# A change to a kernel

A Trainium2 kernel in raw Bass for eight cores. Each change is traced through the code before it is run; then its result is given, and at the end why.

## The inputs

From the reference program:

~~~python
kernel_name = 'mk_macaron_d1_jaxref_1024_383fa0'
~~~

The reference program's inputs, by name, type and shape, before any split over the cores:

~~~text
L0_attn_tokens: float32 [8, 2048, 1024]
L0_attn_Wq: float32 [1024, 1024]
L0_attn_bq: float32 [1024]
L0_attn_Wk: float32 [1024, 1024]
L0_attn_bk: float32 [1024]
L0_attn_Wv: float32 [1024, 1024]
L0_attn_bv: float32 [1024]
L0_attn_Wo: float32 [1024, 1024]
L0_attn_bo: float32 [1024]
L0_attn_dist_scale: float32 []
L0_attn_W1: float32 [1024, 4096]
L0_attn_b1: float32 [4096]
L0_attn_W2: float32 [4096, 1024]
L0_attn_b2: float32 [1024]
L0_attn_ln1_g: float32 [1024]
L0_attn_ln1_b: float32 [1024]
L0_attn_ln2_g: float32 [1024]
L0_attn_ln2_b: float32 [1024]
L0_ffn_Ws1: float32 [1024, 512]
L0_ffn_Ws2: float32 [512, 1024]
L0_ffn_W1: float32 [8, 1024, 512]
L0_ffn_W2: float32 [8, 512, 1024]
L0_ffn_Wr: float32 [1024, 8]
~~~

## The kernel

This version passes the check below. Parts that the changes do not touch are left out, as marked.

~~~python
import contextlib
import itertools
import numpy as np
import concourse.bass as bass
import concourse.mybir as mybir
from concourse.bass_utils import run_bass_kernel_spmd
F32 = mybir.dt.float32
BF16 = mybir.dt.bfloat16
I32 = mybir.dt.int32
AF = mybir.ActivationFunctionType
ALU = mybir.AluOpType
AX = mybir.AxisListType
T = 2048
D = 1024
NDC = 8
NE = 8
FE = 512
FF = 4096
NT = 16
WIDE = 3968
LN_EPS = 1e-5
VCOLS = 2048 + 15 * 1536
def vbase(uc):
    return 2048 + 1536 * (uc - 1) if uc else 0
def piece(w, r, c):
    return w[1024 * r:1024 * r + 1024, 512 * c:512 * c + 512].rearrange("(c p) f -> p c f", p=128)
def as8(a):
    return a.rearrange("p (c f) -> p c f", c=8)
class Seg:
    def __init__(self, tag):
        self.tag = tag
        self.steps = []
        self.ctr = {}
    def on(self, eng, fn, wait=(), inc=True):
        tok = None
        name = None
        if inc:
            name = self.tag + "_" + eng
            self.ctr[name] = self.ctr.get(name, 0) + 1
            tok = (name, self.ctr[name])
        self.steps.append((eng, fn, tuple(w for w in wait if w), (name, 1) if inc else None))
        return tok
    def dma(self, eng, sem, out, in_, wait=(), slow=False, transpose=False):
        name = self.tag + "_q" + sem
        prev = self.ctr.get(name, 0)
        self.ctr[name] = prev + 16
        w = [x for x in wait if x] + ([(name, prev)] if prev else [])
        if transpose:
            fn = lambda e: e.dma_start_transpose(out, in_)
        else:
            fn = lambda e: e.dma_start(out, in_, allow_slow_non_contiguous=slow)
        self.steps.append((eng, fn, tuple(w), (name, 16)))
        return (name, prev + 16)
    def all_tokens(self):
        return [(n, v) for n, v in self.ctr.items() if v > 0]
    def play(self, eng_name, eng, sems, seen):
        for (e, fn, waits, inc) in self.steps:
            if e != eng_name:
                continue
            for (s, v) in waits:
                if seen.get(s, 0) < v:
                    eng.wait_ge(sems[s], v)
                    seen[s] = v
            ins = fn(eng)
            if inc is not None:
                ins.then_inc(sems[inc[0]], inc[1])
class Kern:
    def __init__(self):
        self.nc = bass.Bass("TRN2", target_bir_lowering=False)
    def declare(self):
        nc = self.nc
        def din(name, shape, dtype=F32):
            return nc.dram_tensor(name, shape, dtype, kind="ExternalInput").ap()
        def dint(name, shape, dtype):
            return nc.dram_tensor(name, shape, dtype, kind="Internal").ap()
# ... lines 76 to 93 left out
        self.out_d = nc.dram_tensor("out", [T, D], F32, kind="ExternalOutput").ap()
# ... lines 95 to 103 left out
    def buffers(self, es):
        nc = self.nc
        sb = lambda name, shape, dtype: es.enter_context(nc.sbuf_tensor(name, shape, dtype))
# ... lines 107 to 127 left out
        self.PS = es.enter_context(nc.psum_tensor("PS", [128, 4096], F32))
# ... lines 129 to 156 left out
    def bank(self, i):
        return self.PS[:, 512 * i:512 * (i + 1)]
    def slot(self, k):
        return self.RG[:, 4096 * (k % 4):4096 * (k % 4 + 1)]
    def xnT1(self, dc, lo, n):
        return self.KT[:, T * dc + lo:T * dc + lo + n]
    def xnT2(self, dc, lo, n):
        c = 512 * dc + lo % 512
        return self.xnT2q(lo // 512)[:, c:c + n]
    def xnT2q(self, q):
        half = self.H1[:, :] if q < 2 else self.Y[:, :].bitcast(BF16)
        return half[:, 4096 * (q % 2):4096 * (q % 2) + 4096]
    def xnT2tile(self, i):
        return self.xnT2q(i // 4).rearrange("p (c t) -> p c t", c=8)[:, :, 128 * (i % 4):128 * (i % 4) + 128]
    def small(self):
        k = self.rk % 16
        self.rk += 1
        return [self.ring6[:, 6 * k + j:6 * k + j + 1] for j in range(6)]
    def small_mv(self):
        c = self.small()
        k = (self.rk - 1) % 16
        return c, self.ring6[:, 6 * k:6 * k + 2]
    def ln_stats(self, s, src, mv, wait):
        k = self.bk % 2
        self.bk += 1
        b = self.bns[k]
        s.on("vector", lambda e: e.bn_stats(b[:, 0:6], src[:, 0:512]), wait=list(wait) + [self.bns_done[k]])
        yield 0.69
        t = s.on("vector", lambda e: e.bn_stats(b[:, 6:12], src[:, 512:1024]))
        t = s.on("vector", lambda e: e.bn_aggr(mv, b[:, 0:12]), wait=[t])
        self.bns_done[k] = t
        self.t_stats = t
        yield 0.9
    def ln_rs(self, s, mv, rs, tmp, wait):
        t = s.on("scalar", lambda e: e.activation(tmp, mv[:, 1:2], AF.Ln, bias=LN_EPS, scale=1.0),
                 wait=list(wait) + [self.tok_consts])
        return s.on("scalar", lambda e: e.activation(rs, tmp, AF.Exp, bias=0.0, scale=-0.5), wait=[t])
    def ln_nm(self, s, mv, rs, nm, ng, t_rs):
        t = s.on("vector", lambda e: e.tensor_scalar_mul(ng, mv[:, 0:1], -1.0), wait=[self.t_stats])
        return s.on("scalar", lambda e: e.activation(nm, ng, AF.Identity, bias=0.0, scale=rs), wait=[t, t_rs])
    def mm(self, s, out, lhsT, rhs, first, last, wait=(), inc=False):
        return s.on("tensor", lambda e: e.matmul(out, lhsT, rhs, start=first, stop=last,
                                                 skip_group_check=True), wait=wait, inc=inc)
    def router(self, s, wait, k, mid=None):
# ... lines 201 to 205 left out
        def v(fn, w=()):
            last[0] = s.on("vector", fn, wait=[last[0]] + list(w))
            return last[0]
# ... lines 209 to 224 left out
        def table():
            v(lambda e: e.tensor_tensor(PR3, LT3, bc(self.v2), ALU.is_ge))
            v(lambda e: e.tensor_tensor(PR3, PR3, bc(self.rw), ALU.mult))
            v(lambda e: e.tensor_tensor(eq3, eq3, bc(self.rp1), ALU.mult))
            v(lambda e: e.tensor_add(self.PR, self.PR, self.eq1))
        return t, table
    def router_flag(self, s, t, bank_wait, k, ps):
        fm = self.fm[:, k:k + 1]
        tm = self.mm(s, ps[0:1, 0:1], fm, self.ones[:, 0:1], True, True,
                     wait=[t, self.tok_ones] + list(bank_wait), inc=True)
        return s.on("vector", lambda e: e.tensor_copy(self.flag[:, k:k + 1], ps[0:1, 0:1]), wait=[tm])
# ... lines 236 to 286 left out
        def tile_again(i, tmp, ta, st):
            mv = self.mv2[:, 2 * i:2 * i + 2]
            rs = self.rs2[:, i:i + 1]
            nm = self.nm2[:, i:i + 1]
            c = self.small()
            for _ in self.ln_stats(s, tmp, mv, [ta]):
                pass
            t = self.ln_rs(s, mv, rs, c[0], [self.t_stats])
            t = self.ln_nm(s, mv, rs, nm, c[1], t)
            sg = self.SG[:, 0:D]
            tx = s.on("scalar", lambda e: e.activation(sg, tmp, AF.Identity, bias=nm, scale=rs), wait=[t, st])
            return s.dma("sync", "tr", self.xnT2tile(i), sg, wait=[tx], transpose=True)
# ... lines 299 to 313 left out
        def load(lo, hi, eng="sync"):
            for i in range(lo, hi):
                x_tok.append(s.dma(eng, "x%d" % i, xs[i], self.x0_d[128 * i:128 * i + 128, :]))
# ... lines 317 to 354 left out
        def rows_stats(i, mv, c, wait):
            for _ in self.ln_stats(s, xs[i], mv, wait):
                pass
            return s.on("vector", lambda e: e.tensor_scalar_mul(c[1], mv[:, 0:1], -1.0), wait=[self.t_stats])
        def rows_out(i, mv, rs, nm, c, t):
            t = self.ln_rs(s, mv, rs, c[0], [t])
            t = s.on("scalar", lambda e: e.activation(nm, c[1], AF.Identity, bias=0.0, scale=rs), wait=[t])
            k = sk[0] % ns
            sk[0] += 1
            t = s.on("scalar", lambda e: e.activation(stag[k], xs[i], AF.Identity, bias=nm, scale=rs),
                     wait=[t, stag_free[k]])
            return k, t
        def stats1(i):
            c = self.small()
            half1[i] = c, rows_stats(i, self.mv1[:, 2 * i:2 * i + 2], c, [x_tok[i]])
        def apply1(i):
            c, t = half1[i]
            turned[i] = rows_out(i, self.mv1[:, 2 * i:2 * i + 2], c[2], c[3], c, t)
        def turn(i):
            k, t = turned[i]
            bk = 6 + i % 2
            ps = self.bank(bk).bitcast(BF16)
            for dc in range(NDC):
                tm = s.on("tensor", lambda e, dc=dc: e.transpose(
                    ps[:, 128 * dc:128 * dc + 128], stag[k][:, 128 * dc:128 * dc + 128], self.id[:, :]),
                    wait=[t, tid, bank_free[bk]] if dc == 0 else (), inc=dc == 7)
            stag_free[k] = tm
            turned[i] = tm
        def out1(i):
            bk = 6 + i % 2
            dst = self.KT[:, :].rearrange("p (c t) -> p c t", c=8)[:, :, 128 * i:128 * i + 128]
            src = self.bank(bk).bitcast(BF16).rearrange("p (c t) -> p c t", c=8)
            tr1[i] = s.on("vector", lambda e: e.tensor_copy(dst, src), wait=[turned[i]])
            bank_free[bk] = tr1[i]
# ... lines 389 to 410 left out
        def relu(j):
            b, fc = j // 4, j % 4
            bk, tm = ups[j]
            hf = self.AT[:, 2048 * (b % 2) + 512 * fc:2048 * (b % 2) + 512 * fc + 512]
            tr = s.on("scalar", lambda e: e.activation(hf, self.bank(bk), AF.Relu), wait=[tm, hs_free[b % 2]])
            bank_free[bk] = tr
            ups[j] = tr
        def square(j):
            b, fc = j // 4, j % 4
            hf = self.AT[:, 2048 * (b % 2) + 512 * fc:2048 * (b % 2) + 512 * fc + 512]
            th[b] = s.on("vector", lambda e: e.tensor_mul(hf, hf, hf), wait=[ups[j]])
            if fc == 3:
                bank_free[2] = s.on("vector", lambda e: e.tensor_copy(
                    self.LT[:, 32 * b:32 * b + 32], self.bank(2)[:, 0:32]), wait=[logits[b]])
# ... lines 425 to 439 left out
        def stats2(i):
            for dh in range(2):
                bk, tm = downs[i][dh]
                xh = xs[i][:, 512 * dh:512 * dh + 512]
                t = s.on("vector", lambda e, xh=xh, ps=self.bank(bk): e.scalar_tensor_tensor(
                    xh, ps, 0.5, xh, ALU.mult, ALU.add), wait=[tm])
                bank_free[bk] = t
            c = self.small()
            half2[i] = c, rows_stats(i, self.mv2[:, 2 * i:2 * i + 2], c, [t])
            spill[i] = s.dma("sync", "sp%d" % (i % 8), self.x1_d[128 * i:128 * i + 128, :], xs[i], wait=[t])
        def apply2(i):
            c, t = half2[i]
            k, tn = rows_out(i, self.mv2[:, 2 * i:2 * i + 2], self.rs2[:, i:i + 1], self.nm2[:, i:i + 1], c, t)
            tr2[i] = stag_free[k] = s.dma("sync", "tr%d" % k, self.xnT2tile(i), stag[k],
                                          wait=[tn, tdp[0] if i >= 8 else None], transpose=True)
            x_left[i] = [tn, spill[i]]
        def value(j):
            free = []
            a, e = vbase(j), vbase(j) + (2048 if j == 0 else 1536)
            for k in range(8):
                if a < 2048 * k + 2048 and 2048 * k < e:
                    free += x_left[k]
            if e > 16896:
                free += [st["up"]]
            if e > 20992:
                free += [st["down"]]
            return self.v_tile(s, j, free, [self.tok_ring[0], self.tok_ring[1], tr2[j]], bank_free)
        def table():
            ta = s.on("vector", lambda e: e.tensor_scalar_mul(self.ac, self.ac, -0.125), wait=[tds])
            tb = s.on("vector", lambda e: e.tensor_scalar_mul(self.nmb, self.ac, 2047.0), wait=[ta])
            tb = s.on("vector", lambda e: e.tensor_scalar(self.nmb, self.nmb, 0.0, -1.0, ALU.max, ALU.mult), wait=[tb])
            self.tok_bq = s.on("vector", lambda e: e.tensor_scalar_mul(self.bqc, self.bqc, 0.125), wait=[tcol])
            self.tok_bq = s.on("vector", lambda e: e.tensor_copy(self.wr[:, 64:72], self.bvc), wait=[tcol])
            tdp[0] = s.on("scalar", lambda e: e.activation(self.DP[:, :], wide, AF.Exp, bias=self.nmb, scale=self.ac),
                          wait=[tb, ta] + twds)
            self.tok_dp = tdp[0]
            trw = s.on("vector", lambda e: e.tensor_add(self.XT[0:1, :], self.XT[0:1, :], self.GC[0:1, 0:D]),
                       wait=[tr1a, tr1b])
            self.tok_row3 = s.dma("sync", "rc", self.rowc_d, self.XT[0:1, :], wait=[trw])
            self.tok_gc = s.dma("sync", "gc", self.GC.rearrange("p (r d) -> p r d", r=2),
                                self.rows_d[4:6, :].unsqueeze(0).broadcast_to([128, 2, D]), wait=[trw])
        T1, UP, DOWN, ROW2, VAL = 2, 6, 11, 12, 17
        for k in range(16 + VAL):
            v = value(k - VAL) if 0 <= k - VAL else iter(())
            on = lambda lag: 0 <= k - lag < 16
            if on(T1):
                turn(k - T1)
            if on(UP + 1):
                relu(k - UP - 1)
            if on(ROW2):
                stats2(k - ROW2)
            if on(0):
                stats1(k)
            if on(UP + 1):
                square(k - UP - 1)
            if on(T1):
                out1(k - T1)
            if on(1):
                apply1(k - 1)
            if on(UP):
                up((k - UP) // 4, (k - UP) % 4)
            next(v, None)
            if on(ROW2 + 1):
                apply2(k - ROW2 - 1)
            if on(DOWN):
                down(k - DOWN)
            next(v, None)
            if k == 16:
                table()
            if k - ROW2 - 1 == 11:
                self.tok_ring[2] = s.dma("gpsimd", "r2", as8(self.slot(2)), piece(self.Wk_d, 0, 0),
                                         wait=x_left[8] + x_left[9])
            if k - ROW2 - 1 == 15:
                self.tok_ring[3] = s.dma("gpsimd", "r3", as8(self.slot(3)), piece(self.Wq_d, 0, 0),
                                         wait=x_left[10] + x_left[11] + [tr2[15]])
                self.tok_wk1 = s.dma("gpsimd", "wk1", as8(self.HT[:, :]), piece(self.Wk_d, 0, 1),
                                     wait=x_left[12] + x_left[13])
                tflag, table_pr = self.router(s, [bank_free[2]], 0)
                table_pr()
            if k - VAL == 14:
                self.tok_flag1 = bank_free[2] = self.router_flag(s, tflag, [bank_free[2]], 0, self.bank(2))
        self.tok_qz = s.on("gpsimd", lambda e: e.memset(self.QP[:, 0:2048], 0.0), wait=x_left[14] + x_left[15])
        self.tok_gb = s.dma("sync", "gb", self.GB, self.rowc_d.broadcast_to([128, D]),
                            wait=[self.tok_row3] + x_left[15])
        self.tr2 = tr2
        self.spill = spill
        self.stag_free = stag_free
        self.bank_free = bank_free
        self.tok_moe_pe = st["down"]
    def v_tile(self, s, j, free, ready, bank_free):
        lo, step = vbase(j), 256 if j == 0 else 192
        tile = self.VV[:, lo:lo + 8 * step].rearrange("p (q c) -> p q c", c=step)
        to = s.on("gpsimd", lambda e: e.memset(tile[:, :, 64:step - 64], 1.0), wait=free)
        for hh in range(2):
            bk = 6 + hh
            w = self.slot(hh).rearrange("p (c f) -> p c f", c=8)
            for dc in range(NDC):
                tm = self.mm(s, self.bank(bk), self.xnT2(dc, 128 * j, 128), w[:, dc, :], dc == 0, dc == 7,
                             wait=ready + [bank_free[bk]] if dc == 0 else (), inc=dc == 7)
            dst = self.VV[:, lo + 4 * step * hh:lo + 4 * step * hh + 4 * step].rearrange(
                "p (q r c) -> p q r c", q=4, c=64)[:, :, 0:step // 64:step // 64 - 1, :]
            src = self.bank(bk).rearrange("p (q r c) -> p q r c", q=4, r=2)
            t = s.on("scalar", lambda e, dst=dst, src=src: e.activation(dst, src, AF.Identity, bias=0.0, scale=1.0),
                     wait=[tm] + list(free))
            bank_free[bk] = t
            if hh == 0:
                yield
        self.tok_v_pe = tm
        if j == 0:
            for h in range(1, 16):
                o = 256 * (h // 2) + 128 * (h % 2)
                to = s.on("gpsimd", lambda e, h=h, o=o: e.memset(self.VV[0:h, o:o + 128], 0.0),
                          wait=[t, to] if h == 1 else ())
        self.tok_v = [t, to]
    def chunk_list(self):
        out = [("Wq1", None, None)]
        for tb in range(4):
            out += [(("wo", tb, 0), self.wcWo[0], "wo0"), (("wo", tb, 1), self.wcWo[1], "wo1")]
            out += [(("ga", tb), self.rows_d[0:2, :], "ga")]
            for fh in range(2):
                out += [(("w1", tb, fg), self.wcW1[fg], "w1%d" % fg) for fg in range(4 * fh, 4 * fh + 4)]
                out += [(("w2", tb, dh, fq), self.wcW2[dh, fq], "w2%d%d" % (dh, fq))
                        for dh in range(2) for fq in (2 * fh, 2 * fh + 1)]
            out += [(("s1", tb), self.wcS1, "s1"), (("s2", tb), self.wcS2, "s2")]
        return out
    def ring_load(self, s, freed_by):
        if self.ring_next >= len(self.chunks):
            return
        name, src, kind = self.chunks[self.ring_next]
        k = self.ring_next + 4
        self.ring_next += 1
        dst = self.slot(k)
        sem = "r%d" % (k % 4)
        if kind is None:
            tok = s.dma("gpsimd", "rq", as8(dst), piece(self.Wq_d, 0, 1), wait=[freed_by])
        elif kind == "ga":
            tok = s.dma("sync", sem, dst.bitcast(F32).rearrange("p (r d) -> p r d", r=2),
                        src.unsqueeze(0).broadcast_to([128, 2, D]), wait=[freed_by])
        else:
            tok = s.dma("sync", sem, dst, src, wait=[freed_by, self.tok_wc[kind]])
        self.piece[name] = (k, tok)
    def fill_bank(self):
        k = self.fk % len(self.fbanks)
        self.fk += 1
        return self.fbanks[k]
    def w_piece(self, which, p):
        if which == "k":
            src, tok = (self.slot(2), self.tok_ring[2]) if p < 4 else (self.HT[:, :], self.tok_wk1)
        else:
            src, tok = (self.slot(3), self.tok_ring[3]) if p < 4 else (self.slot(4), self.piece["Wq1"][1])
        c = 128 * (p % 4)
        return src.rearrange("p (c f) -> p c f", c=8)[:, :, c:c + 128], tok
    def proj(self, s, which, p, tq):
        w, tokw = self.w_piece(which, p)
        bk = self.fill_bank()
        ps = self.bank(bk)
        tm = None
        for dc in range(NDC):
            tm = self.mm(s, ps, w[:, dc, :], self.xnT2(dc, 512 * tq, 512), dc == 0, dc == 7,
                         wait=[tokw, self.bank_free[bk]] + self.tr2[4 * tq:4 * tq + 4] if dc == 0 else (),
                         inc=dc == 7)
            if dc < 7:
                yield 1
        if which == "k":
            t = s.on("scalar", lambda e: e.activation(
                self.KT[:, T * p + 512 * tq:T * p + 512 * tq + 512], ps, AF.Identity,
                bias=self.bkc[:, p:p + 1], scale=1.0), wait=[tm, self.tok_cols, self.tok_moe_pe])
            self.bank_free[bk] = t
            self.tok_k[p] = t
        elif tq == 0:
            for hh in range(2):
                lo = 64 * hh
                t = s.on("scalar", lambda e, lo=lo, hh=hh: e.activation(
                    self.q_of(p, hh)[lo:lo + 64, :], ps[lo:lo + 64, :], AF.Identity,
                    bias=self.bqc[lo:lo + 64, p:p + 1], scale=0.125),
                    wait=[tm, self.tok_bq, self.tok_qz, self.q_used.get(p - 2)])
            self.bank_free[bk] = t
            self.tok_q[(0, p)] = [t]
        else:
            k = self.qk % 4
            self.qk += 1
            st = self.SG[:, 512 * k:512 * k + 512]
            t = s.on("vector", lambda e: e.tensor_scalar(
                st, ps, 0.125, self.bqc[:, p:p + 1], ALU.mult, ALU.add), wait=[tm, self.tok_bq] + self.qst[k])
            self.bank_free[bk] = t
            self.qst[k] = [s.dma("sync", "qs%d" % k, self.q_d[tq, p], st, wait=[t])]
            self.tok_qd[(tq, p)] = self.qst[k][0]
        if which == "k" and tq == 3 and p == 3:
            self.ring_load(s, tm)
        if which == "q" and tq == 3 and p == 3:
            self.tok_wq0_last = tm
        if which == "q" and tq == 1 and p == 7:
            self.ring_load(s, tm)
        self.tok_xn2_last = tm
        yield 1
    def out_row(self, s):
        tl = s.dma("sync", "ra2", self.XT[0:1, :], self.rows_d[2:3, :], wait=[self.tok_row3])
        toks = []
        for dh in range(2):
            kk, tw = self.piece[("wo", 0, dh)]
            w = self.slot(kk).rearrange("p (c f) -> p c f", c=8)
            bk = self.fill_bank()
            ps = self.bank(bk)
            for p in range(8):
                tm = self.mm(s, ps[0:1, :], self.wr[:, 64 + p:65 + p], w[:, p, :], p == 0, p == 7,
                             wait=[tw, self.bank_free[bk], self.tok_bq] if p == 0 else (), inc=p == 7)
                if p < 7:
                    yield 1
            xh = self.XT[0:1, 512 * dh:512 * dh + 512]
            t = s.on("vector", lambda e, xh=xh, ps=ps: e.tensor_add(xh, ps[0:1, :], xh), wait=[tm, tl])
            self.bank_free[bk] = t
            toks.append(t)
            yield 1
        f = self.XT[0:1, :]
        hi = [self.XT[32 * j:32 * j + 1, 0:512].bitcast(BF16) for j in range(1, 4)]
        td = []
        for j in range(3):
            t = s.on("vector", lambda e, j=j: e.tensor_copy(hi[j], f), wait=toks)
            for dh in range(2):
                td.append(s.dma("sync", "bo%d" % dh, self.bo6[3 * dh + j:3 * dh + j + 1, :],
                                hi[j][:, 512 * dh:512 * dh + 512], wait=[t]))
            if j < 2:
                toks = [s.on("vector", lambda e, j=j: e.tensor_sub(f, f, hi[j]), wait=[t])]
        self.tok_bo6 = td[-2:]
        self.tok_xt_free = td[-2:]
        self.ring_load(s, self.tok_wq0_last)
    def proj_stream(self, s):
        for p in range(1, 8):
            for tq in range(4):
                yield from self.proj(s, "k", p, tq)
            yield from self.proj(s, "q", p, 0)
            if p < 7:
                for tq in range(1, 4):
                    yield from self.proj(s, "q", p - 1, tq)
        yield from self.out_row(s)
        for tq, p in ((2, 6), (3, 6), (2, 7), (3, 7)):
            yield from self.proj(s, "q", p, tq)
        self.put("proj_y", self.tok_xn2_last)
        for p in (6, 7):
            yield from self.proj(s, "q", p, 1)
        self.put("proj")
    def v_weights(self, uc, h):
        o = 256 * (h // 2) + 128 * (h % 2) if uc == 0 else vbase(uc) + 192 * (h // 2) + 64 * (h % 2)
        return self.VV[:, o:o + 128]
    def q_of(self, p, hh):
        return self.QP[:, 1024 * (p % 2) + 512 * hh:1024 * (p % 2) + 512 * hh + 512]
    def unit_scores(self, s, n):
        tb, p, uc = n // 128, (n // 16) % 8, n % 16
        sl = n % 2
        po = self.PS[:, 1024 * sl:1024 * sl + 1024]
        for hh in range(2):
            tm = self.mm(s, po[:, 512 * hh:512 * hh + 512], self.KT[:, T * p + 128 * uc:T * p + 128 * uc + 128],
                         self.q_of(p, hh), True, True,
                         wait=self.slot_free[sl] + [self.tok_k[p]] + self.tok_q[(tb, p)] if hh == 0 else (),
                         inc=hh == 1)
        k = n % 4
        eb = self.EB[:, 1024 * k:1024 * k + 1024]
        te = s.on("scalar", lambda e: e.activation(eb, po, AF.Exp, bias=-12.0, scale=1.0),
                  wait=[tm, self.e_free[k], self.tok_consts])
        self.slot_free[sl] = [te]
        off = 1920 + 512 * tb - 128 * uc
        dp = self.DP[:, off:off + 512].unsqueeze(1).broadcast_to([128, 2, 512])
        eb3 = eb.rearrange("p (h t) -> p h t", h=2)
        self.tok_p[k] = s.on("vector", lambda e: e.tensor_tensor(eb3, eb3, dp, ALU.mult), wait=[te, self.tok_dp])
        if uc < 15:
            return
        g = 8 * tb + p
        self.q_used[g] = tm
        if 8 <= g + 2 < 32:
            tb2, p2 = (g + 2) // 8, (g + 2) % 8
            toks = []
            for hh in range(2):
                lo = 64 * hh
                toks.append(s.dma("sync", "ql%d" % hh, self.q_of(p2, hh)[lo:lo + 64, :],
                                  self.q_d[tb2, p2, lo:lo + 64, :], wait=[tm, self.tok_qd[(tb2, p2)]]))
            self.tok_q[(tb2, p2)] = toks
    def unit_pv(self, s, n):
        tb, p, uc = n // 128, (n // 16) % 8, n % 16
        k = n % 4
        tm = None
        for hh in range(2):
            tm = self.mm(s, self.bank(4 + hh), self.v_weights(uc, 2 * p + hh),
                         self.EB[:, 1024 * k + 512 * hh:1024 * k + 512 * hh + 512], uc == 0, uc == 15,
                         wait=[self.tok_p[k]] + self.tok_v + ([self.bank_free[4], self.bank_free[5]] if uc == 0 else [])
                         if hh == 0 else (), inc=hh == 1)
        self.e_free[k] = tm
        if uc < 15:
            return
        a, b = self.bank(4), self.bank(5)
        RT = self.RT
        s.on("scalar", lambda e: e.activation(RT[0:64, :], a[64:128, :], AF.Ln, bias=1e-30, scale=1.0),
             wait=[tm, self.tok_rtfree])
        t = s.on("scalar", lambda e: e.activation(RT[64:128, :], b[0:64, :], AF.Ln, bias=1e-30, scale=1.0))
        t = s.on("scalar", lambda e: e.activation(RT[:, :], RT[:, :], AF.Exp, bias=0.0, scale=-1.0), wait=[t])
        for hh, ps in ((0, a), (1, b)):
            lo = 64 * hh
            tv = s.on("vector", lambda e, lo=lo, ps=ps: e.tensor_tensor(
                self.AT[lo:lo + 64, 512 * p:512 * p + 512], ps[lo:lo + 64, :], RT[lo:lo + 64, :], ALU.mult),
                wait=[t, self.tok_wo_last])
            self.bank_free[4 + hh] = tv
        self.tok_rtfree = tv
        if p == 7:
            self.put(("at", tb), tv)
    def put(self, key, tok=None):
        self.done[key] = (self.now, tok)
    def need(self, key, lag=0):
        while key not in self.done or self.now < self.done[key][0] + lag * self.lagging:
            yield 0
        return
    def tok(self, key):
        return self.done[key][1]
    def row_stage(self):
        k = self.stk % 2
        self.stk += 1
        return k, self.SG[:, D * k:D * k + D]
    def post_rows(self, s, b):
        if b == 0:
            yield from self.need("proj_y")
            self.y_free = [self.tok("proj_y")] * 4
        Y = [self.Y[:, D * k:D * k + D] for k in range(4)]
        HTt = self.HT[:, :].rearrange("p (c t) -> p c t", c=8)
        gb = self.GB
        for tt in range(4):
            i = 4 * b + tt
            if b:
                yield from self.need(("out", b - 1, tt))
            self.put(("x1", b, tt), s.dma("sync", "y%d" % tt, Y[tt], self.x1_d[128 * i:128 * i + 128, :],
                                          wait=[self.y_free[tt], self.spill[i]]))
        while ("ga", b) not in self.piece:
            yield 0
        ga = self.slot(self.piece[("ga", b)][0]).bitcast(F32)
        tga = self.piece[("ga", b)][1]
        if b == 0:
            yield from self.need("proj")
            self.ht_free = [self.tok_xn2_last]
            self.stag_free = [self.qst[0] + self.qst[1], self.qst[2] + self.qst[3]]
        rss = [None] * 4
        for tt in range(4):
            yield from self.need(("wo", b, tt), 1)
            c, mv = self.small_mv()
            yield from self.ln_stats(s, Y[tt], mv, [self.tok(("wo", b, tt))])
            tst = self.t_stats
            t = s.on("vector", lambda e, tt=tt, mv=mv: e.scalar_tensor_tensor(
                Y[tt], Y[tt], mv[:, 0:1], ga[:, 0:D], ALU.subtract, ALU.mult), wait=[tst, tga])
            yield 1.28
            trs = self.ln_rs(s, mv, c[2], c[3], [tst])
            rss[tt] = c[2]
            yield 0
            k, sg = self.row_stage()
            tx = s.on("vector", lambda e, tt=tt, rs=c[2], sg=sg: e.scalar_tensor_tensor(
                sg, Y[tt], rs, ga[:, D:2 * D], ALU.mult, ALU.add), wait=[trs, t] + self.stag_free[k])
            tr = s.dma("sync", "tr%d" % k, HTt[:, :, 128 * tt:128 * tt + 128], sg,
                       wait=[tx] + self.ht_free, transpose=True)
            self.stag_free[k] = [tr]
            self.put(("xt1", b, tt), tr)
            yield 1.28
        tga_last = tx
        for tt in range(4):
            t = s.on("vector", lambda e, tt=tt: e.scalar_tensor_tensor(
                Y[tt], Y[tt], rss[tt], gb, ALU.mult, ALU.add), wait=[tx, self.tok_gb])
            yield 1.28
        self.ring_load(s, tga_last)
        self.put(("fin", b), t)
        gc = self.GC
        XT = [self.XT[:, :]] * 4
        txs = [None] * 4
        if b < 3:
            txs[0] = self.x1_again(s, b, 0, XT[0], self.tok_xt_free)
        else:
            XT = [self.KT[:, 2 * D * k:2 * D * k + 2 * D].bitcast(F32) for k in range(4)]
            for tt in range(4):
                t = self.x1_again(s, b, tt, XT[tt], [self.q_used[31]])
                txs[tt] = s.on("vector", lambda e, x=XT[tt]: e.tensor_add(x, x, gc[:, D:2 * D]),
                               wait=[t, self.tok_gc])
                yield 1.22
        late = None
        for tt in range(5):
            if tt < 4:
                yield from self.need(("y", b, tt), 1)
                c, mv = self.small_mv()
                yield from self.ln_stats(s, Y[tt], mv, [self.tok(("y", b, tt))])
                t = s.on("vector", lambda e, tt=tt, mv=mv: e.scalar_tensor_tensor(
                    Y[tt], Y[tt], mv[:, 0:1], gc[:, 0:D], ALU.subtract, ALU.mult), wait=[self.t_stats, self.tok_gc])
                yield 1.28
                trs = self.ln_rs(s, mv, c[2], c[3], [self.t_stats])
            if late is not None:
                self.ln3_out(s, b, HTt, *late)
            if tt == 4:
                break
            if b < 3:
                txs[tt] = s.on("vector", lambda e, x=XT[tt]: e.tensor_add(x, x, gc[:, D:2 * D]),
                               wait=[txs[tt], self.tok_gc])
                yield 1.22
            t = s.on("vector", lambda e, tt=tt, rs=c[2]: e.scalar_tensor_tensor(
                Y[tt], Y[tt], rs, XT[tt], ALU.mult, ALU.add), wait=[trs, t, txs[tt]])
            if b == 3:
                pass
            elif tt < 3:
                txs[tt + 1] = self.x1_again(s, b, tt + 1, XT[0], [t])
            else:
                self.tok_xt_free = [t]
            yield 1.28
            c, mv = self.small_mv()
            yield from self.ln_stats(s, Y[tt], mv, [t])
            t = s.on("vector", lambda e, c=c, mv=mv: e.tensor_scalar_mul(c[5], mv[:, 0:1], -1.0), wait=[self.t_stats])
            late = tt, Y[tt], c, mv, t
            if not self.lagging:
                self.ln3_out(s, b, HTt, *late)
                late = None
        yield 0
    def ln3_out(self, s, b, HTt, tt, y, c, mv, t):
        rs, nm = c[2], c[3]
        trs = self.ln_rs(s, mv, rs, c[4], [t])
        t = s.on("scalar", lambda e: e.activation(nm, c[5], AF.Identity, bias=0.0, scale=rs), wait=[trs])
        k, sg = self.row_stage()
        t = s.on("scalar", lambda e: e.activation(sg, y, AF.Identity, bias=nm, scale=rs),
                 wait=[t] + self.stag_free[k])
        tr = s.dma("sync", "tr%d" % k, HTt[:, :, 128 * tt:128 * tt + 128], sg, wait=[t, self.tok_ffn1], transpose=True)
        self.stag_free[k] = [tr]
        self.put(("xn3", b, tt), tr)
    def x1_again(self, s, b, tt, dst, wait):
        i = 4 * b + tt
        return s.dma("sync", "xt" if b < 3 else "xt%d" % tt, dst, self.x1_d[128 * i:128 * i + 128, :], wait=wait)
    def post_fill(self, s, b):
        Y = [self.Y[:, D * k:D * k + D] for k in range(4)]
        pieces = self.piece
        yield from self.need(("at", b), 4)
        for tt in range(4):
            i = 4 * b + tt
            yield from self.need(("x1", b, tt), 3)
            for dh in range(2):
                kk, tw = pieces[("wo", b, dh)]
                bk = self.fill_bank()
                ps = self.bank(bk)
                w = as8(self.slot(kk))
                for p in range(8):
                    self.mm(s, ps, self.AT[:, 512 * p + 128 * tt:512 * p + 128 * tt + 128], w[:, p, :],
                            p == 0, False, wait=[tw, self.bank_free[bk], self.tok(("at", b))] if p == 0 else ())
                    yield 1
                tm = self.mm(s, ps, self.sel[:, 128 * dh:128 * dh + 128], self.bo6[:, :], False, True,
                             wait=self.tok_bo6 + [self.tok_sel], inc=True)
                yh = Y[tt][:, 512 * dh:512 * dh + 512]
                t = s.on("vector", lambda e, yh=yh, ps=ps, i=i: e.scalar_tensor_tensor(
                    yh, yh, self.rs2[:, i:i + 1], ps, ALU.mult, ALU.add), wait=[tm, self.tok(("x1", b, tt))])
                self.bank_free[bk] = t
                if dh == 1:
                    self.put(("wo", b, tt), t)
                yield 1
        self.tok_wo_last = tm
        self.put(("wo_all", b))
        self.ring_load(s, tm)
        self.ring_load(s, tm)
        tdown = None
        for fh in range(2):
            th = None
            order = [(fg, fc, 0, 512) for fg in range(4 * fh, 4 * fh + 4) for fc in range(4)]
            if fh == 0:
                order = [(fg, fc, lo, 256) for lo in (0, 256) for fg in (0, 1, 2) for fc in range(4)] + order[12:]
            for fg, fc, lo, nn in order:
                if fh == 0 and fc == 0:
                    last = (lo + nn) // 128 - 1
                    yield from self.need(("xt1", b, last), 3)
                    tr = [self.tok(("xt1", b, tt)) for tt in range(last + 1)]
                kk, tw = pieces[("w1", b, fg)]
                w = as8(self.slot(kk))
                bk = self.fill_bank()
                ps = self.bank(bk)[:, 0:nn]
                for dc in range(NDC):
                    tm = self.mm(s, ps, w[:, dc, 128 * fc:128 * fc + 128], self.HT[:, 512 * dc + lo:512 * dc + lo + nn],
                                 dc == 0, dc == 7, wait=[tw, self.bank_free[bk]] + tr if dc == 0 else (), inc=dc == 7)
                    if dc < 7 and (nn == 512 or dc % 2):
                        yield 1
                g = 4 * fg + fc
                hf = self.H1[:, 512 * (g % 16) + lo:512 * (g % 16) + lo + nn]
                th = s.on("scalar", lambda e, g=g, ps=ps, hf=hf: e.activation(
                    hf, ps, AF.Relu, bias=self.b1c[:, g:g + 1], scale=1.0),
                    wait=[tm, self.tok_cols, tdown])
                self.bank_free[bk] = th
                yield 1
                if fc == 3 and lo + nn == 512:
                    yield from self.need(("fin", b))
                    self.ring_load(s, tm)
            self.tok_ffn1 = tm
            order = [(dh, tt) for dh in range(2) for tt in range(4)]
            if fh == 1:
                order = [(dh, tt) for tt in range(4) for dh in range(2)]
            for dh, tt in order:
                bk = self.fill_bank()
                ps = self.bank(bk)
                for g in range(16):
                    kk, tw = pieces[("w2", b, dh, 2 * fh + g // 8)]
                    w = as8(self.slot(kk))
                    tm = self.mm(s, ps, self.H1[:, 512 * g + 128 * tt:512 * g + 128 * tt + 128], w[:, g % 8, :],
                                 g == 0, g == 15,
                                 wait=([tw] if g % 8 == 0 else []) + ([self.bank_free[bk], th] if g == 0 else []),
                                 inc=g % 8 == 7)
                    if tt == 3 and g % 8 == 7:
                        self.ring_load(s, tm)
                    if g < 15:
                        yield 1
                yh = Y[tt][:, 512 * dh:512 * dh + 512]
                t = s.on("vector", lambda e, yh=yh, ps=ps: e.tensor_add(yh, ps, yh), wait=[tm, self.tok(("fin", b))])
                self.bank_free[bk] = t
                if fh == 1 and dh == 1:
                    self.put(("y", b, tt), t)
                yield 1
            tdown = tm
        k1, ts1 = pieces[("s1", b)]
        k2, ts2 = pieces[("s2", b)]
        w1 = as8(self.slot(k1))
        w2 = self.slot(k2).rearrange("p (c f) -> p c f", c=4)
        wr = as8(self.wr[:, 0:64])
        hs = self.H1[:, 0:2048]
        for lo, hi in ((0, 2), (2, 4)) if b < 3 else ((0, 2), (2, 3), (3, 4)):
            yield from self.need(("xn3", b, hi - 1), 3)
            tr = [self.tok(("xn3", b, tt)) for tt in range(hi)]
            nn = 128 * (hi - lo)
            for fc in range(4):
                bk = self.fill_bank()
                ps = self.bank(bk)[:, 0:nn]
                for dc in range(NDC):
                    c = 512 * dc + 128 * lo
                    tm = self.mm(s, ps, w1[:, dc, 128 * fc:128 * fc + 128], self.HT[:, c:c + nn],
                                 dc == 0, dc == 7, wait=[ts1, self.bank_free[bk]] + tr if dc == 0 else (), inc=dc == 7)
                    if dc < 7 and dc % 2:
                        yield 1
                hf = hs[:, 512 * fc + 128 * lo:512 * fc + 128 * lo + nn]
                t = s.on("scalar", lambda e, hf=hf, ps=ps: e.activation(hf, ps, AF.Relu), wait=[tm])
                self.bank_free[bk] = t
                th = s.on("vector", lambda e, hf=hf: e.tensor_mul(hf, hf, hf), wait=[t])
                yield 1
            if hi == 4:
                self.ring_load(s, tm)
            bk = self.fill_bank()
            for tt in range(lo, hi):
                for dc in range(NDC):
                    tm = self.mm(s, self.bank(bk)[:, 8 * tt:8 * tt + 8],
                                 self.HT[:, 512 * dc + 128 * tt:512 * dc + 128 * tt + 128], wr[:, dc, :],
                                 dc == 0, dc == 7, wait=[self.bank_free[bk]] if dc == 0 else (), inc=dc == 7)
                    if dc % 4 == 3:
                        yield 1
            tlt = self.bank_free[bk] = s.on("vector", lambda e, bk=bk, lo=lo, hi=hi: e.tensor_copy(
                self.LT[:, 32 * b + 8 * lo:32 * b + 8 * hi], self.bank(bk)[:, 8 * lo:8 * hi]), wait=[tm])
            if hi == 4:
                tx = s.dma("sync", "xn3", self.xn3_d.rearrange("p (c t) -> p c t", c=8)[:, :, 512 * b:512 * b + 512],
                           self.HT[:, :].rearrange("p (c t) -> p c t", c=8), wait=tr)
                self.ht_free = [tm, tx]
            for tt in range(lo, hi):
                outs = []
                for dh in range(2):
                    bk = self.fill_bank()
                    ps = self.bank(bk)
                    for fc in range(4):
                        tm = self.mm(s, ps, hs[:, 512 * fc + 128 * tt:512 * fc + 128 * tt + 128],
                                     w2[:, fc, 512 * dh:512 * dh + 512], fc == 0, fc == 3,
                                     wait=[ts2, th, self.bank_free[bk]] if fc == 0 else (), inc=fc == 3)
                        if fc < 3:
                            yield 1
                    outs.append((bk, tm))
                    if 4 * b + tt < 15:
                        self.moe_out(s, b, tt, dh, *outs[dh])
                    yield 1
            if 4 * b + tt == 15:
                tflag, table = self.router(
                    s, [tlt], 1, lambda: [self.moe_out(s, b, tt, dh, *outs[dh]) for dh in range(2)])
                bk = self.fill_bank()
                self.tok_flag2 = self.router_flag(s, tflag, [self.bank_free[bk]], 1, self.bank(bk))
                self.bank_free[bk] = self.tok_flag2
                table()
        self.ring_load(s, tm)
    def moe_out(self, s, b, tt, dh, bk, tm):
        y = self.Y[:, D * tt:D * tt + D]
        yh = y[:, 512 * dh:512 * dh + 512]
        t = s.on("vector", lambda e: e.scalar_tensor_tensor(yh, self.bank(bk), 0.5, yh, ALU.mult, ALU.add), wait=[tm])
        self.bank_free[bk] = t
        if dh:
            i = 4 * b + tt
            self.y_free[tt] = s.dma("sync", "o%d" % tt, self.out_d[128 * i:128 * i + 128, :], y, wait=[t])
            self.put(("out", b, tt))
    def phase_b(self, s):
        self.bank_free = list(self.bank_free)
        self.fk = 0
        self.fbanks = [6, 7]
        self.qk = 0
        self.stk = 0
        self.ring_next = 0
        self.now = 0
        self.lagging = 1
        self.done = {}
        self.piece = {}
        self.chunks = self.chunk_list()
        sf = self.stag_free
        self.qst = [[sf[0]], [sf[0]], [sf[1]], [sf[1]]]
        self.e_free = sf[2:6]
        self.tok_k = {}
        self.tok_q = {}
        self.q_used = {}
        self.tok_qd = {}
        bf = self.bank_free
        self.slot_free = [[bf[0], bf[1]], [bf[2], bf[3]]]
        self.tok_p = [None] * 4
        self.tok_rtfree = None
        self.tok_wo_last = self.tok_moe_pe
        wc = {}
        self.tok_wc = wc
        for tq in range(4):
            for _ in self.proj(s, "k", 0, tq):
                pass
        for _ in self.proj(s, "q", 0, 0):
            pass
        s.on("gpsimd", lambda e: e.nop(), wait=[self.tok_k[0]], inc=False)
        self.ring_load(s, self.tok_v_pe)
        order = [("wo%d" % dh, as8(self.wcWo[dh]), piece(self.Wo_d, 0, dh)) for dh in range(2)]
        for fh in range(2):
            order += [("w1%d" % fg, as8(self.wcW1[fg]), piece(self.W1a_d, 0, fg)) for fg in range(4 * fh, 4 * fh + 4)]
            order += [("w2%d%d" % (dh, fq), as8(self.wcW2[dh, fq]), piece(self.W2a_d, fq, dh))
                      for dh in range(2) for fq in (2 * fh, 2 * fh + 1)]
        order += [("s1", as8(self.wcS1), self.Ws1_d.rearrange("(c p) f -> p c f", p=128)),
                  ("s2", self.wcS2.rearrange("p (c f) -> p c f", c=4), self.Ws2_d.rearrange("(c p) f -> p c f", p=128))]
        for i, (name, dst, src) in enumerate(order):
            wc[name] = s.dma("gpsimd", "c%d" % (i % 2), dst, src)
        self.ring_load(s, self.tok_v_pe)
        fills = itertools.chain(self.proj_stream(s), *[self.post_fill(s, b) for b in range(4)])
        rows = itertools.chain(*[self.post_rows(s, b) for b in range(4)])
        sizes = [8 * 59 + 16] + [72 + 512 + 64 + 8] * 3
        row_t = 0.0
        left = 0
# ... lines 1067 to 1111 left out
        while key is None or key not in self.done:
# ... lines 1113 to 1122 left out
    def build(self):
# ... lines 1124 to 1146 left out
        for seg in (A, G1, B, G2):
            for name in seg.ctr:
                sems[name] = es.enter_context(nc.semaphore(name))
        block = es.enter_context(nc.Block())
        def whole(eng_name):
            def body(eng):
                seen = {}
                A.play(eng_name, eng, sems, seen)
                self.branch(eng_name, eng, sems, seen, self.tok_flag1, 0, A.all_tokens(), G1)
                B.play(eng_name, eng, sems, seen)
                self.branch(eng_name, eng, sems, seen, self.tok_flag2, 1, A.all_tokens() + B.all_tokens(), G2)
                if eng_name == "sync":
                    for (sn, v) in B.all_tokens():
                        if "_q" in sn:
                            eng.wait_ge(sems[sn], v)
            return body
# ... lines 1163 to 1168 left out
        return nc
    def branch(self, eng_name, eng, sems, seen, tok, k, before, seg):
        if seen.get(tok[0], 0) < tok[1]:
            eng.wait_ge(sems[tok[0]], tok[1])
            seen[tok[0]] = tok[1]
        val = eng.value_load(self.flag[0:1, k:k + 1].bitcast(I32))
        with eng.If(val != 0):
# ... lines 1176 to 1183 left out
def build_nc():
    return Kern().build()
_WIDE_CONST = None
def _consts():
    global _WIDE_CONST
    if _WIDE_CONST is None:
        pcol = np.arange(128, dtype=np.float32)[:, None]
        j = np.arange(WIDE, dtype=np.float32)[None, :]
        _WIDE_CONST = np.abs(pcol - (j - 1920.0)).astype(np.float32)
    return {"widea": _WIDE_CONST, "ident": np.eye(128, dtype=np.float32),
            "sel": np.repeat(np.arange(2)[None, :] == np.arange(6)[:, None] // 3, 128, axis=1).astype(np.float32)}
def kernel(**inputs):
    n = 8
    toks = np.ascontiguousarray(inputs["L0_attn_tokens"])
    def r(name):
        return np.ascontiguousarray(inputs[name])
# ... lines 1200 to 1215 left out
    for c in range(n):
        m = dict(shared)
        m["x0"] = np.ascontiguousarray(toks[c])
        in_maps.append(m)
    res = run_bass_kernel_spmd(nc, in_maps, core_ids=list(range(n)))
    return np.stack([res.results[c]["out"] for c in range(n)], axis=0)
~~~

## The check

Each version is built for the chip and then run in the instruction-level simulator with its race detector on. The run must end, and the outputs must be finite and agree with the reference within bounds. A version can fail by a data race, a semaphore race, a deadlock, NaN or inf, wrong values, a read of memory that it has not written, or a refusal by the build. The simulator fills memory that was never written with NaN and refuses most reads of bytes that still belong to an earlier tile.

## Change 1, to the kernel above

~~~diff
--- before.py
+++ after.py
@@ -650,6 +650,11 @@
             self.bank_free[bk] = t
             toks.append(t)
             yield 1
+        self.put("row_sum", toks)
+        self.ring_load(s, self.tok_wq0_last)
+    def out_row_pieces(self, s):
+        yield from self.need("row_sum")
+        toks = self.tok("row_sum")
         f = self.XT[0:1, :]
         hi = [self.XT[32 * j:32 * j + 1, 0:512].bitcast(BF16) for j in range(1, 4)]
         td = []
@@ -658,11 +663,12 @@
             for dh in range(2):
                 td.append(s.dma("sync", "bo%d" % dh, self.bo6[3 * dh + j:3 * dh + j + 1, :],
                                 hi[j][:, 512 * dh:512 * dh + 512], wait=[t]))
+            yield 1.95 if j else 0.75
             if j < 2:
                 toks = [s.on("vector", lambda e, j=j: e.tensor_sub(f, f, hi[j]), wait=[t])]
         self.tok_bo6 = td[-2:]
         self.tok_xt_free = td[-2:]
-        self.ring_load(s, self.tok_wq0_last)
+        self.put("row")
     def proj_stream(self, s):
         for p in range(1, 8):
             for tq in range(4):
@@ -754,6 +760,7 @@
         return k, self.SG[:, D * k:D * k + D]
     def post_rows(self, s, b):
         if b == 0:
+            yield from self.out_row_pieces(s)
             yield from self.need("proj_y")
             self.y_free = [self.tok("proj_y")] * 4
         Y = [self.Y[:, D * k:D * k + D] for k in range(4)]
@@ -863,6 +870,8 @@
     def post_fill(self, s, b):
         Y = [self.Y[:, D * k:D * k + D] for k in range(4)]
         pieces = self.piece
+        if b == 0:
+            yield from self.need("row")
         yield from self.need(("at", b), 4)
         for tt in range(4):
             i = 4 * b + tt
~~~

### Trace

1. The hunks in order.
- Hunk 1: `out_row` now ends after the two adds with `self.put("row_sum", toks)` and `self.ring_load(s, self.tok_wq0_last)`. The rest becomes a new generator `out_row_pieces`, which starts with `need("row_sum")`. It touches `XT`, `done` and the ring slot order.
- Hunk 2: a `yield` is added in each j trip, and the old `ring_load` is replaced by `self.put("row")`. It touches `hi[j]`, `bo6`, semaphores `bo0` and `bo1`, `tok_bo6` and `tok_xt_free`.
- Hunk 3: `post_rows` with b == 0 runs `out_row_pieces` first.
- Hunk 4: `post_fill` with b == 0 needs `"row"` before anything else.

2. The moved `ring_load`. It emits one DMA with `wait=[freed_by, ...]` and advances `ring_next`. Calls before it: two in `phase_b` (Wq1 as k=4, `wo 0 0` as k=5) and one in `proj` at k, p=3, tq=3 (`wo 0 1`, k=6). This call loads `ga` as k=7, slot 3, freed by `tok_wq0_last`. In the old code nothing yielded between the last add's `yield 1` and this call, so it is emitted at the same point of the fills stream. The index and the wait are unchanged.

3. Sync queue order. The `ga` load now stands ahead of the `bo` DMAs. It waits on a matmul token from q, p=3, which was emitted long before. `Seg.on` and `Seg.dma` hand out a token only when the step is appended, so every wait names an earlier step. With waits pointing only backwards in one global list, the engine streams cannot form a cycle.

4. The pieces, run by hand.
- j=0: `tensor_copy(hi[0], f)` waits on both add tokens. DMAs on `bo0` (16) and `bo1` (16) wait on `t`. After the yield, `tensor_sub(f, f, hi[0])` waits on `t`.
- j=1: the copy into partition 64 waits on that subtract. The DMAs wait on `t` and on the previous count 16, reaching 32.
- j=2: partition 96, counts 48, a yield of 1.95, no subtract.

Other vector work may now fall between a copy and its subtract. Each link carries its own semaphore wait, so the inserted work changes no dependence. `td[-2:]` is (`bo0`, 48) and (`bo1`, 48), and the `prev` chain covers the earlier four DMAs.

5. The two-input subtract. `f` starts at partition 0 and `hi[j]` at 32 or 64, in different quadrants. The Trainium skill, VectorE: DVE Perf Modes, describes a hang when a later Vector instruction follows such an instruction with no wait on it, no explicit drain and no held instruction after it, up to and including the later one, and their second reads share a quadrant. Here the next Vector step after the subtract is the copy of trip j+1, with no yield between them, and `wait=toks` names that subtract. The exposure is closed by that wait. The operands themselves are untouched by the diff.

6. Can another writer reach `XT` during the yields? The printed writers are the `ra2` load, which comes before the adds through `tl`, and `x1_again(s, b, 0, XT[0], self.tok_xt_free)`. The latter lies later in the same `post_rows` generator, after `tok_xt_free` is set. It waits on the last `bo` DMAs, which follow the last copy, which follows both subtracts. The layout of `XT` is in `buffers`, left out. The printed waits on it are the same as before.

7. Is `tok_bo6` read before it is set? Its reader is `wait=self.tok_bo6 + [self.tok_sel]` in `post_fill`. Hunk 4 holds that generator until `"row"` is in `done`, and `put("row")` follows the assignment. The `sel` matmul therefore waits on counts 48 and 48.

8. Can the generators block each other at build time?
- Rows needs `"row_sum"`, which fills puts without needing anything from rows.
- Fills continues through the remaining `proj` calls and puts `"proj_y"` and `"proj"`, then needs `"row"`.
- Rows reaches `put("row")` after three timed yields and no further `need`.
- Rows then needs `"proj_y"`, which fills puts before it blocks.

No cycle exists among these keys. Both new needs use lag 0, so `now < done[key][0]` is false once the key is put. The driver loop of `phase_b` is left out. The printed yields follow the forms already used: 0 when blocked, and a duration in rows.

9. Other state at b == 0. `while ("ga", b) not in self.piece` is satisfied by step 2's load. The `x1` load into `Y` still waits on `tok("proj_y")` and `spill[i]`. The fill banks keep their `bank_free` tokens, and the pieces use no PSUM. Attention steps may be interleaved slightly differently, but they take their tokens at emission. `tok_wo_last` is still assigned in `post_fill` before `("wo_all", b)` is put.

10. Weighing. No fault follows from the printed lines, and the arithmetic is the same sequence of instructions. The riskiest moved access is the `sel` matmul's read of `bo6`, now written from another generator. It is closed by `yield from self.need("row")` together with `wait=self.tok_bo6`. The remaining doubt is the unprinted driver's handling of the new blocking yields. The forecast is a pass.

Verdict before the run: it passes the check (chance of passing: 88 in 100).

### Result

The version passed the check.

## Why change 1 passed

A near version failed with a data race:

~~~text
RaceCondition: Serialization hazard (Vector (DVE) instruction with SBUF inputs in different quadrants then Vector (DVE) read through the second SBUF read interface): the earlier instruction is DVE instruction #373 and engine DVE is only synchronized with DVE instructions through #372 when the current instruction issues; the earlier instruction's two SBUF tensor inputs start in different quadrants (groups of 32 partitions), the current one has two SBUF tensor inputs or may run in a two-port perf mode (trn2: and reads a quadrant of the earlier one's second input), and the engine does not wait until it is empty before any instruction after the earlier one, the current one included: it can hang. [cut]
~~~

From that version to this one:

~~~diff
--- before.py
+++ after.py
@@ -664,8 +664,7 @@
                 td.append(s.dma("sync", "bo%d" % dh, self.bo6[3 * dh + j:3 * dh + j + 1, :],
                                 hi[j][:, 512 * dh:512 * dh + 512], wait=[t]))
-            yield 0.75
+            yield 1.95 if j else 0.75
             if j < 2:
                 toks = [s.on("vector", lambda e, j=j: e.tensor_sub(f, f, hi[j]), wait=[t])]
-                yield 1.25
         self.tok_bo6 = td[-2:]
         self.tok_xt_free = td[-2:]
~~~

The most fragile place is `e.tensor_sub(f, f, hi[j])`: `f` starts at partition 0, `hi[0]` at 32 and `hi[1]` at 64. The deciding rule is in the Trainium skill, VectorE: DVE Perf Modes, and the near version's message agrees with it. After a Vector instruction whose two SBUF inputs start in different quadrants, a later one can hang if its second read shares a quadrant with the earlier second input and no wait on the earlier instruction, no explicit drain and no held instruction comes after it, up to and including the later one.

In this version the only yield of a trip, `yield 1.95 if j else 0.75`, stands before the subtract. The next Vector step is `tensor_copy(hi[j], f)` with `wait=toks`, which names that subtract. The kernel before the change had no yield in this loop, so the same wait protected it.

The near version had `yield 1.25` after the subtract, which let the driver emit other Vector work there. The message names no source lines. #373 is likely the subtract. The later instruction is likely `tensor_tensor(eb3, eb3, dp, ALU.mult)` in `unit_scores`: it has two SBUF inputs, `dp` spans all four quadrants, and `wait=[te, self.tok_dp]` names no Vector token. Neither version was run on a chip (not run).

The trace in hindsight. Step 5 decided it: no yield separates the subtract from the copy that waits on it.

Step 6 is false in "The printed writers are the `ra2` load ... and `x1_again`". The add behind `trw` in `table` and `tensor_add(x, x, gc[:, D:2 * D])` in `post_rows` also write `XT`. They are ordered through `tok_row3` and `txs[tt]`.

Step 10 called the `sel` matmul's read of `bo6` the riskiest access; the near version's failure points to the subtract. The counts hold: k=7, slot 3, and 16, 32, 48.

Step 8 rested on the left-out driver loop, step 6 on the left-out layout of `XT`. The pass settles both doubts for the build and the simulator.

To carry over. When yields are added to a generator whose steps are interleaved with other Vector work, find each Vector instruction whose two SBUF inputs start in different quadrants. Check that the next Vector step emitted waits on it, with no yield between them.
